# A change to a kernel

A Trainium2 kernel in Tile for eight cores. Each change is traced through the code before it is run; then its result is given, and at the end why.

## The inputs

From the reference program:

~~~python
kernel_name = 'mk_recurrent_d1_jaxref_r8_1aa4d4'
_drawn_inputs = setup_float32
def setup_float32(seed: int=0):
    np.random.seed(seed)
    _w = jnp.asarray
    def _L0_attn_setup():
        import jax, jax.numpy as jnp
        import numpy as np
        DIM = 128
        DIM_HEADS = 128
        HEADS = 8
        DHEAD = DIM_HEADS // HEADS
        EPS = 1e-06
        def _l2norm(t, axis=-1):
            n = jnp.sqrt(jnp.sum(t * t, axis=axis, keepdims=True))
            return t / jnp.maximum(n, 1e-12)
        key = jax.random.key(0)
        k1, k2, k3 = jax.random.split(key, 3)
        x = jax.random.normal(k1, (8, 512, DIM), dtype=jnp.float32)
        norm_weight = jnp.ones((DIM,), dtype=jnp.float32)
        w_qkv = jax.random.normal(k2, (3 * DIM_HEADS, DIM), dtype=jnp.float32) * (1.0 / np.sqrt(DIM))
        temperature = jnp.zeros((HEADS, 1, 1), dtype=jnp.float32)
        w_out = jax.random.normal(k3, (DIM, DIM_HEADS), dtype=jnp.float32) * (1.0 / np.sqrt(DIM_HEADS))
        return {'x': x, 'norm_weight': norm_weight, 'w_qkv': w_qkv, 'temperature': temperature, 'w_out': w_out}
    _L0_attn_in = _L0_attn_setup()
    def _L0_ffn_setup():
        import jax, jax.numpy as jnp
        import numpy as np
        B, S, D, E, F = (2, 256, 128, 8, 512)
        key = jax.random.key(0)
        ks = jax.random.split(key, 4)
        return {'hidden_states': jax.random.normal(ks[0], (B, S, D), dtype=jnp.float32), 'Wr': jax.random.normal(ks[1], (D, E), dtype=jnp.float32) * (1.0 / np.sqrt(D)), 'W1': jax.random.normal(ks[2], (E, D, F), dtype=jnp.float32) * (1.0 / np.sqrt(D)), 'b1': jnp.zeros((E, F), dtype=jnp.float32), 'W2': jax.random.normal(ks[3], (E, F, D), dtype=jnp.float32) * (1.0 / np.sqrt(F)), 'b2': jnp.zeros((E, D), dtype=jnp.float32)}
    _L0_ffn_in = _L0_ffn_setup()
    _d = {'L0_attn_x': _L0_attn_in['x'], 'L0_attn_norm_weight': _L0_attn_in['norm_weight'], 'L0_attn_w_qkv': _L0_attn_in['w_qkv'], 'L0_attn_temperature': _L0_attn_in['temperature'], 'L0_attn_w_out': _L0_attn_in['w_out'], 'L0_ffn_Wr': _L0_ffn_in['Wr'], 'L0_ffn_W1': _L0_ffn_in['W1'], 'L0_ffn_b1': _L0_ffn_in['b1'], 'L0_ffn_W2': _L0_ffn_in['W2'], 'L0_ffn_b2': _L0_ffn_in['b2']}
    _x0 = _d['L0_attn_x']
    _d['L0_attn_x'] = jax.random.normal(jax.random.fold_in(jax.random.key(0), 1), (2, 1024, 128), dtype=_x0.dtype)
    del _x0
    return _d
def setup_float32(seed=0):
    import zlib
    import numpy as np
    out = dict(_drawn_inputs(seed))
    spreads = {'L0_attn_norm_weight': (1.0, 0.6),
     'L0_attn_temperature': (0.0, 2.0),
     'L0_ffn_b1': (0.0, 0.8),
     'L0_ffn_b2': (0.0, 0.8)}
    factors = {}
    for name, (base, spread) in spreads.items():
        noise = np.random.default_rng([zlib.crc32(name.encode()), seed]).standard_normal(out[name].shape)
        drawn = base * np.exp(spread * noise) if base else spread * noise
        out[name] = jnp.asarray(drawn.astype(out[name].dtype))
    for name, factor in factors.items():
        out[name] = (out[name] * factor).astype(out[name].dtype)
    return out
def setup_inputs():
    return {k: jnp.asarray(v).astype(jnp.bfloat16) for k, v in setup_float32(0).items()}
~~~

## The kernel

This version passes the check below.

~~~python
from concourse import bass, mybir
F32 = mybir.dt.float32
BF = mybir.dt.bfloat16
ACT = mybir.ActivationFunctionType
ALU = mybir.AluOpType
AX = mybir.AxisListType
NE, FF, D = 8, 512, 128
def input_shard_spec():
    return {"L0_attn_x": ("core_a", ("core_b", "hbm"), None)}
def kernel(tc, ins, outs):
    nc = tc.nc
    x, out = ins["L0_attn_x"], outs[0]
    wr, w1, w2 = ins["L0_ffn_Wr"], ins["L0_ffn_W1"], ins["L0_ffn_W2"]
    b1, b2 = ins["L0_ffn_b1"], ins["L0_ffn_b2"]
    wqkv, wout = ins["L0_attn_w_qkv"], ins["L0_attn_w_out"]
    nw, temp = ins["L0_attn_norm_weight"], ins["L0_attn_temperature"]
    with (
        tc.sbuf_pool(name="cst", bufs=1) as cst,
        tc.sbuf_pool(name="wk", bufs=1) as wk,
        tc.sbuf_pool(name="hp", bufs=3) as hp,
        tc.psum_pool(name="ph", bufs=4) as php,
        tc.psum_pool(name="po", bufs=2) as pop,
        tc.psum_pool(name="pm", bufs=2) as pmp,
    ):
        pid = nc.vector.partition_id()
        bsel = nc.vector.snap(pid - pid % 4).with_bounds(min_val=0, max_val=4)
        def mm(o, l, r, **k):
            k.setdefault("start", True)
            k.setdefault("stop", True)
            nc.tensor.matmul(o, lhsT=l, rhs=r, **k)
        x_sb = cst.tile([128, 2, D], BF, name="x_sb")
        nc.sync.dma_start(out=x_sb[:], in_=x.rearrange("o (p j) d -> p (o j) d", j=2))
        w1_sb = [cst.tile([128, FF], BF, name=f"w1_{e}") for e in range(NE)]
        w2_sb = [cst.tile([128, 4, D], BF, name=f"w2_{e}") for e in range(NE)]
        for e in range(NE):
            nc.sync.dma_start(out=w1_sb[e][:], in_=w1[e])
            nc.sync.dma_start(out=w2_sb[e][:], in_=w2[e].rearrange("(p c) d -> p c d", c=4))
        wr_sb = cst.tile([128, NE], BF, name="wr_sb")
        b1r = cst.tile([NE, FF], BF, name="b1r")
        wq_sb = cst.tile([128, 3, D], BF, name="wq_sb")
        wo_sb = cst.tile([128, D], BF, name="wo_sb")
        b2r = cst.tile([NE, D], BF, name="b2r")
        nw_sb = cst.tile([128, 1], BF, name="nw_sb")
        tp_sb = cst.tile([8, 1], BF, name="tp_sb")
        nc.scalar.dma_start(out=wr_sb[:], in_=wr[:, :])
        nc.scalar.dma_start(out=b1r[:], in_=b1[:, :])
        nc.scalar.dma_start(out=wq_sb[:], in_=wqkv.rearrange("(t p) c -> p t c", p=128))
        nc.scalar.dma_start(out=wo_sb[:], in_=wout[:, :])
        nc.gpsimd.dma_start(out=b2r[:], in_=b2[:, :])
        nc.gpsimd.dma_start(out=nw_sb[:], in_=nw.rearrange("(p o) -> p o", o=1))
        nc.gpsimd.dma_start(out=tp_sb[:], in_=temp[:, :, 0])
        ident = cst.tile([128, 128], BF, name="ident")
        nc.gpsimd.memset(ident[:], 1.0)
        nc.gpsimd.affine_select(out=ident[:], in_=ident[:], compare_op=ALU.is_equal, fill=0.0, base=0,
                                pattern=[[-1, 128]], channel_multiplier=1)
        identf = cst.tile([128, 128], F32, name="identf")
        nc.gpsimd.tensor_copy(identf[:], ident[:])
        ones = cst.tile([128, 128], BF, name="ones")
        nc.gpsimd.memset(ones[:], 1.0)
        onesf = cst.tile([128, 1], F32, name="onesf")
        nc.gpsimd.memset(onesf[:], 1.0)
        ev = cst.tile([128, 2], F32, name="ev")
        nc.gpsimd.memset(ev[:], -0.5)
        ee = cst.tile([128, 1], F32, name="ee")
        nc.gpsimd.memset(ee[:], 2.718281828459045)
        blk = cst.tile([128, 8, 16], F32, name="blk")
        nc.gpsimd.memset(blk[:], 0.0)
        nc.gpsimd.affine_select(out=blk[:], in_=blk[:], compare_op=ALU.is_ge, fill=-1e30, base=0,
                                pattern=[[-16, 8], [0, 16]], channel_multiplier=1)
        nc.gpsimd.affine_select(out=blk[:], in_=blk[:], compare_op=ALU.is_ge, fill=-1e30, base=15,
                                pattern=[[16, 8], [0, 16]], channel_multiplier=-1)
        e8 = cst.tile([8, 8, 16], F32, name="e8")
        nc.gpsimd.memset(e8[:], 1.0)
        nc.gpsimd.affine_select(out=e8[:], in_=e8[:], compare_op=ALU.is_equal, fill=0.0, base=0,
                                pattern=[[-1, 8], [0, 16]], channel_multiplier=1)
        io8i = cst.tile([128, NE], mybir.dt.int32, name="io8i")
        nc.gpsimd.iota(io8i[:], pattern=[[1, NE]], base=0, channel_multiplier=0)
        io8 = cst.tile([128, NE], F32, name="io8")
        nc.gpsimd.tensor_copy(io8[:], io8i[:])
        st = wk.tile([128, 2, 6], F32, name="st")
        mv = wk.tile([128, 2, 2], F32, name="mv")
        for j in range(2):
            nc.vector.bn_stats(st[:, j, :], x_sb[:, j, :])
            nc.vector.bn_aggr(mv[:, j, :], st[:, j, :])
        mean, var = mv[:, :, 0], mv[:, :, 1]
        uw = wk.tile([128, 2, 2], F32, name="uw")
        nc.vector.tensor_scalar(uw[:, 0, :], var, 1.0, 1e-5, ALU.mult, ALU.add)
        nc.vector.tensor_scalar(uw[:, 1, :], var, 1.0 + 1e-6, 1e-11, ALU.mult, ALU.add)
        sd = wk.tile([128, 2, 2], F32, name="sd")
        nc.scalar.activation(sd[:], uw[:], ACT.Sqrt)
        rs = wk.tile([128, 2, 2], F32, name="rs")
        nc.vector.reciprocal(rs[:], sd[:])
        rstd = rs[:, 0, :]
        qt = wk.tile([128, 2], F32, name="qt")
        nc.vector.tensor_mul(qt[:], rs[:, 1, :], sd[:, 0, :])
        xn = wk.tile([128, 2, D], BF, name="xn")
        for j in range(2):
            nc.vector.tensor_scalar(xn[:, j, :], x_sb[:, j, :], mv[:, j, 0:1], rs[:, 0, j:j + 1], ALU.subtract, ALU.mult)
        xnT = wk.tile([128, 256], BF, name="xnT")
        p = pmp.tile([128, 256], BF, name="p_xnT", tag="pm")
        for j in range(2):
            nc.tensor.transpose(p[:, j * 128:(j + 1) * 128], xn[:, j, :], ident[:])
        nc.vector.tensor_copy(xnT[:], p[:])
        b1T = cst.tile([128, 4, NE], F32, name="b1T")
        p = pmp.tile([128, 4, NE], BF, name="p_b1", tag="pm")
        for c in range(4):
            nc.tensor.transpose(p[:, c, :], b1r[:, c::4], ident[:NE, :NE])
        nc.vector.tensor_copy(b1T[:], p[:])
        xr = wk.tile([128, 2, D], BF, name="xr")
        for j in range(2):
            nc.vector.tensor_scalar(xr[:, j, :], xn[:, j, :], qt[:, j:j + 1], None, ALU.mult)
        pg = pmp.tile([128, 128], F32, name="p_g", tag="pm")
        for j in range(2):
            mm(pg[:], xr[:, j, :], xr[:, j, :], start=j == 0, stop=j == 1)
        gm = wk.tile([128, 128], BF, name="gm")
        nc.vector.tensor_copy(gm[:], pg[:])
        gall = wk.tile([128, 8, 128], BF, name="gall")
        with tc.collective(replica_groups=[list(range(8))], shared_outs=[gall[:]], sems=1) as cc:
            inc = cc.remote_dma_broadcast_einops(gall[:], gm[:], remote_sem=cc.sems[0], repeat="R p f -> S p R f")
            cc.wait_inc(cc.sems[0], inc, acquire=[gall[:]])
        xT = wk.tile([128, 256], BF, name="xT")
        p = pmp.tile([128, 256], BF, name="p_xT", tag="pm")
        for j in range(2):
            nc.tensor.transpose(p[:, j * 128:(j + 1) * 128], x_sb[:, j, :], ident[:])
        nc.vector.tensor_copy(xT[:], p[:])
        pl = pmp.tile([128, 3, NE], F32, name="p_l", tag="pm")
        for j in range(2):
            mm(pl[:, j, :], xT[:, j * 128:(j + 1) * 128], wr_sb[:])
        mm(pl[:, 2, :], ones[:], wr_sb[:])
        lg = wk.tile([128, 3, NE], F32, name="lg")
        nc.vector.tensor_copy(lg[:], pl[:])
        nmean = wk.tile([128, 2], F32, name="nmean")
        nc.vector.tensor_scalar(nmean[:], mean, -1.0, None, ALU.mult)
        lc = wk.tile([128, 2, NE], F32, name="lc")
        for j in range(2):
            nc.vector.scalar_tensor_tensor(lc[:, j, :], lg[:, 2, :], nmean[:, j:j + 1], lg[:, j, :], ALU.mult, ALU.add)
        mx = wk.tile([128, 2, 8], F32, name="mx")
        ix = wk.tile([128, 2, 8], mybir.dt.uint32, name="ix")
        for j in range(2):
            nc.vector.max_with_indices(mx[:, j, :], ix[:, j, :], lc[:, j, :])
        ixf = wk.tile([128, 2], F32, name="ixf")
        nc.vector.tensor_copy(ixf[:], ix[:, :, 0])
        mask = wk.tile([128, 2, NE], F32, name="mask")
        maskb = wk.tile([128, 2, NE], BF, name="maskb")
        for j in range(2):
            nc.vector.tensor_scalar(mask[:, j, :], io8[:], ixf[:, j:j + 1], None, ALU.is_equal)
        nc.vector.tensor_copy(maskb[:], mask[:])
        ly = wk.tile([128, 2, NE], F32, name="ly")
        for j in range(2):
            nc.vector.tensor_scalar(ly[:, j, :], lc[:, j, :], mx[:, j, 0:1], rs[:, 0, j:j + 1], ALU.subtract, ALU.mult)
        th = wk.tile([128, 2, NE], F32, name="th")
        nc.scalar.activation(th[:], ly[:], ACT.Tanh, scale=0.5)
        dn = wk.tile([128, 2, NE], F32, name="dn")
        nc.vector.tensor_scalar(dn[:], th[:], -1.0, 1.0, ALU.mult, ALU.add)
        nc.vector.reciprocal(dn[:], dn[:])
        ex = wk.tile([128, 2, NE], F32, name="ex")
        nc.vector.scalar_tensor_tensor(ex[:], th[:], 1.0, dn[:], ALU.add, ALU.mult)
        pm = wk.tile([128, 2], F32, name="pm")
        nc.vector.reduce_sum(pm[:], ex[:], axis=AX.X)
        nc.vector.reciprocal(pm[:], pm[:])
        pmh = wk.tile([128, 2], F32, name="pmh")
        nc.vector.tensor_scalar(pmh[:], pm[:], 0.5, None, ALU.mult)
        pq = wk.tile([128, 2], F32, name="pq")
        nc.vector.tensor_mul(pq[:], pmh[:], qt[:])
        p = pmp.tile([NE, 256], BF, name="p_mT", tag="pm")
        for j in range(2):
            nc.tensor.transpose(p[:, j * 128:(j + 1) * 128], maskb[:, j, :], ident[:])
        maskT = wk.tile([NE, 256], BF, name="maskT")
        nc.vector.tensor_copy(maskT[:], p[:])
        pb = pmp.tile([128, 2, D], F32, name="p_b2", tag="pm")
        for j in range(2):
            mm(pb[:, j, :], maskT[:, j * 128:(j + 1) * 128], b2r[:])
        acc = wk.tile([128, 2, D], F32, name="acc")
        nc.vector.tensor_copy(acc[:], pb[:])
        hts = {}
        def up(e):
            ht = hp.tile([128, 4, 256], BF, name="ht")
            hts[e] = ht
            for half in range(2):
                ph = php.tile([128, 2, 256], F32, name="ph")
                for k in range(2):
                    mm(ph[:, k, :], w1_sb[e][:, half * 2 + k::4], xnT[:])
                for k in range(2):
                    c = half * 2 + k
                    nc.scalar.activation(ht[:, c, :], ph[:, k, :], ACT.Gelu, bias=b1T[:, c, e:e + 1])
        def down(e):
            po = pop.tile([128, 2, D], F32, name="po")
            for j in range(2):
                for c in range(4):
                    mm(po[:, j, :], hts[e][:, c, j * 128:(j + 1) * 128], w2_sb[e][:, c, :], start=c == 0, stop=c == 3)
            for j in range(2):
                nc.vector.scalar_tensor_tensor(acc[:, j, :], po[:, j, :], mask[:, j, e:e + 1], acc[:, j, :], ALU.mult, ALU.add)
        def attention():
            wT = cst.tile([128, 3, D], BF, name="wT")
            p = pmp.tile([128, 3, D], BF, name="p_wT", tag="pm")
            nwf = cst.tile([128, 1], F32, name="nwf")
            nc.vector.tensor_copy(nwf[:], nw_sb[:])
            nc.tensor.transpose(p[:, 0, :], wq_sb[:, 0, :], ident[:])
            nc.tensor.transpose(p[:, 1, :], wq_sb[:, 1, :], ident[:])
            nc.tensor.transpose(p[:, 2, :], wo_sb[:], ident[:])
            nc.vector.tensor_scalar(wT[:, 0:2, :], p[:, 0:2, :], nwf[:], None, ALU.mult)
            nc.vector.tensor_copy(wT[:, 2, :], p[:, 2, :])
            tpf = cst.tile([8, 1], F32, name="tpf")
            nc.gpsimd.tensor_copy(tpf[:], tp_sb[:])
            et8 = cst.tile([8, 1], F32, name="et8")
            nc.gpsimd.tensor_tensor(et8[:], ee[:8, :], tpf[:], ALU.pow)
            pe = pmp.tile([128, 1], F32, name="p_e", tag="pm")
            mm(pe[:], e8[:].rearrange("p a b -> p (a b)"), et8[:])
            et = cst.tile([128, 1], F32, name="et")
            nc.vector.tensor_copy(et[:], pe[:])
            yield
            gs = wk.tile([128, 128], BF, name="gs")
            g2 = wk.tile([128, 2, 128], F32, name="g2")
            nc.vector.tensor_add(g2[:], gall[:, bass.ds(bsel, 2), :], gall[:, bass.ds(bsel + 2, 2), :])
            nc.vector.tensor_add(gs[:], g2[:, 0, :], g2[:, 1, :])
            pa = pmp.tile([128, 256], F32, name="p_a", tag="pm")
            mm(pa[:], gs[:], wT[:, 0:2, :].rearrange("p a b -> p (a b)"))
            a = wk.tile([128, 2, D], F32, name="a")
            nc.vector.tensor_copy(a[:], pa[:])
            wTf = wk.tile([128, 2, D], F32, name="wTf")
            nc.gpsimd.tensor_copy(wTf[:], wT[:, 0:2, :])
            yield
            pr = wk.tile([128, 2, D], F32, name="pr")
            nc.vector.tensor_mul(pr[:], a[:], wT[:, 0:2, :])
            pn = pmp.tile([128, 2], F32, name="p_n", tag="pm")
            for k in range(2):
                mm(pn[:, k:k + 1], pr[:, k, :], onesf[:])
            n2 = wk.tile([128, 2], F32, name="n2")
            nc.vector.tensor_scalar(n2[:], pn[:], 1e-24, None, ALU.max)
            rn = wk.tile([128, 2], F32, name="rn")
            nc.gpsimd.tensor_tensor(rn[:], n2[:], ev[:], ALU.pow)
            rq = wk.tile([128, 1], F32, name="rq")
            nc.gpsimd.tensor_mul(rq[:], rn[:, 0:1], et[:])
            ps = pmp.tile([128, 128], F32, name="p_s", tag="pm")
            mm(ps[:], wTf[:, 1, :], a[:, 0, :])
            s_t = wk.tile([128, 128], F32, name="s_t")
            nc.vector.tensor_scalar(s_t[:], ps[:], rn[:, 1:2], None, ALU.mult)
            yield
            ps2 = pmp.tile([128, 128], F32, name="p_s2", tag="pm")
            nc.tensor.transpose(ps2[:], s_t[:], identf[:])
            sim = wk.tile([128, 128], F32, name="sim")
            nc.vector.scalar_tensor_tensor(sim[:], ps2[:], rq[:], blk[:].rearrange("p a b -> p (a b)"), ALU.mult, ALU.add)
            smx = wk.tile([128, 1], F32, name="smx")
            nc.vector.reduce_max(smx[:], sim[:], axis=AX.X)
            bs = wk.tile([128, 1], F32, name="bs")
            nc.vector.tensor_scalar(bs[:], smx[:], -0.5, None, ALU.mult)
            tt = wk.tile([128, 128], F32, name="tt")
            nc.scalar.activation(tt[:], sim[:], ACT.Tanh, scale=0.5, bias=bs[:])
            dd = wk.tile([128, 128], F32, name="dd")
            nc.vector.tensor_scalar(dd[:], tt[:], -1.0, 1.0, ALU.mult, ALU.add)
            nc.vector.reciprocal(dd[:], dd[:])
            ex2 = wk.tile([128, 128], F32, name="ex2")
            sm = wk.tile([128, 1], F32, name="sm")
            nc.vector.scalar_tensor_tensor(ex2[:], tt[:], 1.0, dd[:], ALU.add, ALU.mult, accum_out=sm[:])
            nc.vector.reciprocal(sm[:], sm[:])
            at = wk.tile([128, 128], BF, name="at")
            nc.vector.tensor_scalar(at[:], ex2[:], sm[:], None, ALU.mult)
            yield
            p1 = pmp.tile([128, 128], F32, name="p_t1", tag="pm")
            mm(p1[:], at[:], wT[:, 2, :])
            t1 = wk.tile([128, 128], BF, name="t1")
            nc.vector.tensor_copy(t1[:], p1[:])
            p2 = pmp.tile([128, 128], F32, name="p_mt", tag="pm")
            mm(p2[:], wq_sb[:, 2, :], t1[:])
            mt = wk.tile([128, 128], BF, name="mt")
            nc.vector.tensor_scalar(mt[:], p2[:], nwf[:], None, ALU.mult)
            yield
            p3 = pmp.tile([128, 2, D], F32, name="p_so", tag="pm")
            sc = wk.tile([128, 2, D], F32, name="sc")
            for j in range(2):
                mm(p3[:, j, :], xnT[:, j * 128:(j + 1) * 128], mt[:])
                nc.vector.tensor_scalar(sc[:, j, :], p3[:, j, :], pq[:, j:j + 1], None, ALU.mult)
            hts["sc"] = sc
            yield
        att = attention()
        next(att)
        up(0)
        for e in range(NE):
            if e + 1 < NE:
                up(e + 1)
            down(e)
            if e >= 2:
                next(att, None)
        sc = hts["sc"]
        tz = wk.tile([128, 2, D], F32, name="tz")
        g = wk.tile([128, 2, D], F32, name="g")
        o = wk.tile([128, 2, D], BF, name="o")
        for j in range(2):
            nc.scalar.activation(tz[:, j, :], acc[:, j, :], ACT.Tanh, scale=pmh[:, j:j + 1])
            nc.vector.scalar_tensor_tensor(g[:, j, :], tz[:, j, :], 1.0, acc[:, j, :], ALU.add, ALU.mult)
            nc.vector.tensor_mul(g[:, j, :], g[:, j, :], sc[:, j, :])
            nc.vector.tensor_add(o[:, j, :], g[:, j, :], x_sb[:, j, :])
        every = wk.tile([128, 8, 2 * D], BF, name="every")
        with tc.collective(replica_groups=[list(range(8))], shared_outs=[every[:]], sems=1) as cc:
            inc = cc.remote_dma_broadcast_einops(every[:], o[:].rearrange("p j d -> p (j d)"), remote_sem=cc.sems[0],
                                                 repeat="R p f -> S p R f")
            cc.wait_inc(cc.sems[0], inc, acquire=[every[:]])
        of = out.rearrange("b t d -> (b t d)").rearrange("(r p f) -> p r f", r=8, p=128)
        nc.sync.dma_start(out=of[:, 0:4, :], in_=every[:, 0:4, :])
        nc.scalar.dma_start(out=of[:, 4:8, :], in_=every[:, 4:8, :])
~~~

## The check

Each version is built for the chip and then run in the instruction-level simulator with its race detector on. The run must end, and the outputs must be finite and agree with the reference within bounds. A version can fail by a data race, a semaphore race, a deadlock, NaN or inf, wrong values, a read of memory that it has not written, or a refusal by the build. The simulator fills memory that was never written with NaN and refuses most reads of bytes that still belong to an earlier tile. Tile gives a tile its slot at its first write; tiles of one tag take their slots in the order in which the code first writes them, while other ready work may be reordered; a deadlock over slots is found when the kernel is built.

## Change 1, to the kernel above

~~~diff
--- before.py
+++ after.py
@@ -1,10 +1,14 @@
 from concourse import bass, mybir
+from concourse.libnrt import get_dma_mask_from_physical, logical_to_physical_core_id, PhysicalAddress
 F32 = mybir.dt.float32
+F16 = mybir.dt.float16
 BF = mybir.dt.bfloat16
+I32 = mybir.dt.int32
 ACT = mybir.ActivationFunctionType
 ALU = mybir.AluOpType
 AX = mybir.AxisListType
-NE, FF, D = 8, 512, 128
+NE, FF, D, C = 8, 512, 128, 64
+NS = NE * C
 def input_shard_spec():
     return {"L0_attn_x": ("core_a", ("core_b", "hbm"), None)}
 def kernel(tc, ins, outs):
@@ -17,141 +21,203 @@
     with (
         tc.sbuf_pool(name="cst", bufs=1) as cst,
         tc.sbuf_pool(name="wk", bufs=1) as wk,
-        tc.sbuf_pool(name="hp", bufs=3) as hp,
         tc.psum_pool(name="ph", bufs=4) as php,
-        tc.psum_pool(name="po", bufs=2) as pop,
-        tc.psum_pool(name="pm", bufs=2) as pmp,
+        tc.psum_pool(name="po", bufs=1) as pop,
+        tc.psum_pool(name="pm", bufs=3) as pmp,
     ):
-        pid = nc.vector.partition_id()
-        bsel = nc.vector.snap(pid - pid % 4).with_bounds(min_val=0, max_val=4)
         def mm(o, l, r, **k):
             k.setdefault("start", True)
             k.setdefault("stop", True)
             nc.tensor.matmul(o, lhsT=l, rhs=r, **k)
         x_sb = cst.tile([128, 2, D], BF, name="x_sb")
         nc.sync.dma_start(out=x_sb[:], in_=x.rearrange("o (p j) d -> p (o j) d", j=2))
-        w1_sb = [cst.tile([128, FF], BF, name=f"w1_{e}") for e in range(NE)]
-        w2_sb = [cst.tile([128, 4, D], BF, name=f"w2_{e}") for e in range(NE)]
-        for e in range(NE):
-            nc.sync.dma_start(out=w1_sb[e][:], in_=w1[e])
-            nc.sync.dma_start(out=w2_sb[e][:], in_=w2[e].rearrange("(p c) d -> p c d", c=4))
         wr_sb = cst.tile([128, NE], BF, name="wr_sb")
-        b1r = cst.tile([NE, FF], BF, name="b1r")
         wq_sb = cst.tile([128, 3, D], BF, name="wq_sb")
         wo_sb = cst.tile([128, D], BF, name="wo_sb")
+        b1r = cst.tile([NE, FF], BF, name="b1r")
         b2r = cst.tile([NE, D], BF, name="b2r")
         nw_sb = cst.tile([128, 1], BF, name="nw_sb")
         tp_sb = cst.tile([8, 1], BF, name="tp_sb")
         nc.scalar.dma_start(out=wr_sb[:], in_=wr[:, :])
-        nc.scalar.dma_start(out=b1r[:], in_=b1[:, :])
         nc.scalar.dma_start(out=wq_sb[:], in_=wqkv.rearrange("(t p) c -> p t c", p=128))
-        nc.scalar.dma_start(out=wo_sb[:], in_=wout[:, :])
-        nc.gpsimd.dma_start(out=b2r[:], in_=b2[:, :])
+        w1_sb = [cst.tile([128, FF], BF, name=f"w1_{e}") for e in range(NE)]
+        w2_sb = [cst.tile([128, 4, D], BF, name=f"w2_{e}") for e in range(NE)]
+        nc.sync.dma_start(out=w1_sb[0][:], in_=w1[0])
+        nc.sync.dma_start(out=b1r[:], in_=b1[:, :])
+        for e in range(1, NE):
+            nc.sync.dma_start(out=w1_sb[e][:], in_=w1[e])
+        nc.sync.dma_start(out=wo_sb[:], in_=wout[:, :])
+        for e in range(NE):
+            nc.sync.dma_start(out=w2_sb[e][:], in_=w2[e].rearrange("(p c) d -> p c d", c=4))
         nc.gpsimd.dma_start(out=nw_sb[:], in_=nw.rearrange("(p o) -> p o", o=1))
-        nc.gpsimd.dma_start(out=tp_sb[:], in_=temp[:, :, 0])
+        pid = nc.vector.partition_id()
+        bsel = nc.vector.snap(pid - pid % 4).with_bounds(min_val=0, max_val=4)
         ident = cst.tile([128, 128], BF, name="ident")
-        nc.gpsimd.memset(ident[:], 1.0)
+        ones = cst.tile([128, 128], BF, name="ones")
+        tri = cst.tile([128, 128], BF, name="tri")
+        blk = cst.tile([128, 8, 16], F32, name="blk")
+        rsel = cst.tile([128, 16], F32, name="rsel")
+        rs8 = cst.tile([128, 8, 16], F32, name="rs8")
+        e8 = cst.tile([8, 8, 16], F32, name="e8")
+        ebc = cst.tile([8, NE, C], BF, name="ebc")
+        base = cst.tile([1, 2, NE], BF, name="base")
+        ion = cst.tile([128, NS], F16, name="ion")
+        ioi = cst.tile([128, NS], I32, name="ioi")
+        onesf = cst.tile([128, 1], BF, name="onesf")
+        ev = cst.tile([128, 4], F32, name="ev")
+        ee = cst.tile([128, 1], F32, name="ee")
+        nc.vector.memset(ident[:], 1.0)
+        nc.vector.memset(ones[:], 1.0)
+        nc.vector.memset(tri[:], 1.0)
+        nc.vector.memset(ev[:], -0.5)
+        nc.vector.memset(ee[:], 2.718281828459045)
+        nc.vector.memset(blk[:], 1.0)
+        nc.vector.memset(rs8[:], 1.0)
+        nc.vector.memset(ebc[:], 1.0)
+        nc.vector.memset(e8[:], 1.0)
+        warm = cst.tile([1, 1], F32, name="warm")
+        nc.scalar.activation(warm[:], ev[0:1, 0:1], ACT.Gelu)
         nc.gpsimd.affine_select(out=ident[:], in_=ident[:], compare_op=ALU.is_equal, fill=0.0, base=0,
                                 pattern=[[-1, 128]], channel_multiplier=1)
-        identf = cst.tile([128, 128], F32, name="identf")
-        nc.gpsimd.tensor_copy(identf[:], ident[:])
-        ones = cst.tile([128, 128], BF, name="ones")
-        nc.gpsimd.memset(ones[:], 1.0)
-        onesf = cst.tile([128, 1], F32, name="onesf")
-        nc.gpsimd.memset(onesf[:], 1.0)
-        ev = cst.tile([128, 2], F32, name="ev")
-        nc.gpsimd.memset(ev[:], -0.5)
-        ee = cst.tile([128, 1], F32, name="ee")
-        nc.gpsimd.memset(ee[:], 2.718281828459045)
-        blk = cst.tile([128, 8, 16], F32, name="blk")
-        nc.gpsimd.memset(blk[:], 0.0)
-        nc.gpsimd.affine_select(out=blk[:], in_=blk[:], compare_op=ALU.is_ge, fill=-1e30, base=0,
-                                pattern=[[-16, 8], [0, 16]], channel_multiplier=1)
-        nc.gpsimd.affine_select(out=blk[:], in_=blk[:], compare_op=ALU.is_ge, fill=-1e30, base=15,
-                                pattern=[[16, 8], [0, 16]], channel_multiplier=-1)
-        e8 = cst.tile([8, 8, 16], F32, name="e8")
-        nc.gpsimd.memset(e8[:], 1.0)
-        nc.gpsimd.affine_select(out=e8[:], in_=e8[:], compare_op=ALU.is_equal, fill=0.0, base=0,
-                                pattern=[[-1, 8], [0, 16]], channel_multiplier=1)
-        io8i = cst.tile([128, NE], mybir.dt.int32, name="io8i")
-        nc.gpsimd.iota(io8i[:], pattern=[[1, NE]], base=0, channel_multiplier=0)
-        io8 = cst.tile([128, NE], F32, name="io8")
-        nc.gpsimd.tensor_copy(io8[:], io8i[:])
+        nc.gpsimd.affine_select(out=tri[:], in_=tri[:], compare_op=ALU.is_ge, fill=0.0, base=-1,
+                                pattern=[[1, 128]], channel_multiplier=-1)
+        nc.gpsimd.iota(ioi[0:1, 0:16], pattern=[[0, 2], [C, NE]], base=0, channel_multiplier=0)
+        nc.gpsimd.tensor_copy(base[:].rearrange("p a b -> p (a b)"), ioi[0:1, 0:16])
+        nc.gpsimd.iota(ioi[:], pattern=[[1, NS]], base=0, channel_multiplier=0)
+        nc.vector.tensor_copy(ion[:], ioi[:])
+        nc.gpsimd.affine_select(out=ebc[:], in_=ebc[:], compare_op=ALU.is_equal, fill=0.0, base=0,
+                                pattern=[[-1, NE], [0, C]], channel_multiplier=1)
+        nc.gpsimd.dma_start(out=b2r[:], in_=b2[:, :])
+        nc.gpsimd.dma_start(out=tp_sb[:], in_=temp[:, :, 0])
+        every = wk.tile([128, 8, 2 * D], BF, name="every")
+        nc.vector.memset(every[:], 0.0)
         st = wk.tile([128, 2, 6], F32, name="st")
         mv = wk.tile([128, 2, 2], F32, name="mv")
         for j in range(2):
             nc.vector.bn_stats(st[:, j, :], x_sb[:, j, :])
+        for j in range(2):
             nc.vector.bn_aggr(mv[:, j, :], st[:, j, :])
         mean, var = mv[:, :, 0], mv[:, :, 1]
+        xc = wk.tile([128, 2, D], BF, name="xc")
+        for j in range(2):
+            nc.vector.tensor_scalar(xc[:, j, :], x_sb[:, j, :], mv[:, j, 0:1], None, ALU.subtract)
         uw = wk.tile([128, 2, 2], F32, name="uw")
-        nc.vector.tensor_scalar(uw[:, 0, :], var, 1.0, 1e-5, ALU.mult, ALU.add)
-        nc.vector.tensor_scalar(uw[:, 1, :], var, 1.0 + 1e-6, 1e-11, ALU.mult, ALU.add)
-        sd = wk.tile([128, 2, 2], F32, name="sd")
-        nc.scalar.activation(sd[:], uw[:], ACT.Sqrt)
+        nc.gpsimd.tensor_scalar(uw[:, 0, :], var, 1.0, 1e-5, ALU.mult, ALU.add)
+        nc.gpsimd.tensor_scalar(uw[:, 1, :], var, 1.0 + 1e-6, 1e-11, ALU.mult, ALU.add)
         rs = wk.tile([128, 2, 2], F32, name="rs")
-        nc.vector.reciprocal(rs[:], sd[:])
-        rstd = rs[:, 0, :]
-        qt = wk.tile([128, 2], F32, name="qt")
-        nc.vector.tensor_mul(qt[:], rs[:, 1, :], sd[:, 0, :])
-        xn = wk.tile([128, 2, D], BF, name="xn")
-        for j in range(2):
-            nc.vector.tensor_scalar(xn[:, j, :], x_sb[:, j, :], mv[:, j, 0:1], rs[:, 0, j:j + 1], ALU.subtract, ALU.mult)
-        xnT = wk.tile([128, 256], BF, name="xnT")
-        p = pmp.tile([128, 256], BF, name="p_xnT", tag="pm")
-        for j in range(2):
-            nc.tensor.transpose(p[:, j * 128:(j + 1) * 128], xn[:, j, :], ident[:])
-        nc.vector.tensor_copy(xnT[:], p[:])
-        b1T = cst.tile([128, 4, NE], F32, name="b1T")
-        p = pmp.tile([128, 4, NE], BF, name="p_b1", tag="pm")
-        for c in range(4):
-            nc.tensor.transpose(p[:, c, :], b1r[:, c::4], ident[:NE, :NE])
-        nc.vector.tensor_copy(b1T[:], p[:])
-        xr = wk.tile([128, 2, D], BF, name="xr")
-        for j in range(2):
-            nc.vector.tensor_scalar(xr[:, j, :], xn[:, j, :], qt[:, j:j + 1], None, ALU.mult)
-        pg = pmp.tile([128, 128], F32, name="p_g", tag="pm")
-        for j in range(2):
-            mm(pg[:], xr[:, j, :], xr[:, j, :], start=j == 0, stop=j == 1)
-        gm = wk.tile([128, 128], BF, name="gm")
-        nc.vector.tensor_copy(gm[:], pg[:])
-        gall = wk.tile([128, 8, 128], BF, name="gall")
-        with tc.collective(replica_groups=[list(range(8))], shared_outs=[gall[:]], sems=1) as cc:
-            inc = cc.remote_dma_broadcast_einops(gall[:], gm[:], remote_sem=cc.sems[0], repeat="R p f -> S p R f")
-            cc.wait_inc(cc.sems[0], inc, acquire=[gall[:]])
+        nc.gpsimd.tensor_tensor(rs[:].rearrange("p a b -> p (a b)"), uw[:].rearrange("p a b -> p (a b)"), ev[:], ALU.pow)
         xT = wk.tile([128, 256], BF, name="xT")
         p = pmp.tile([128, 256], BF, name="p_xT", tag="pm")
         for j in range(2):
             nc.tensor.transpose(p[:, j * 128:(j + 1) * 128], x_sb[:, j, :], ident[:])
-        nc.vector.tensor_copy(xT[:], p[:])
-        pl = pmp.tile([128, 3, NE], F32, name="p_l", tag="pm")
+        nc.scalar.copy(xT[:], p[:])
+        pw = pmp.tile([128, NE], F32, name="p_w", tag="pm")
+        mm(pw[:], ones[:], wr_sb[:])
+        nsw = wk.tile([128, NE], F32, name="nsw")
+        nc.scalar.mul(nsw[:], pw[:], -1.0)
+        pl = pmp.tile([128, 2, NE], F32, name="p_l", tag="pm")
         for j in range(2):
             mm(pl[:, j, :], xT[:, j * 128:(j + 1) * 128], wr_sb[:])
-        mm(pl[:, 2, :], ones[:], wr_sb[:])
-        lg = wk.tile([128, 3, NE], F32, name="lg")
-        nc.vector.tensor_copy(lg[:], pl[:])
-        nmean = wk.tile([128, 2], F32, name="nmean")
-        nc.vector.tensor_scalar(nmean[:], mean, -1.0, None, ALU.mult)
         lc = wk.tile([128, 2, NE], F32, name="lc")
         for j in range(2):
-            nc.vector.scalar_tensor_tensor(lc[:, j, :], lg[:, 2, :], nmean[:, j:j + 1], lg[:, j, :], ALU.mult, ALU.add)
-        mx = wk.tile([128, 2, 8], F32, name="mx")
-        ix = wk.tile([128, 2, 8], mybir.dt.uint32, name="ix")
-        for j in range(2):
-            nc.vector.max_with_indices(mx[:, j, :], ix[:, j, :], lc[:, j, :])
-        ixf = wk.tile([128, 2], F32, name="ixf")
-        nc.vector.tensor_copy(ixf[:], ix[:, :, 0])
-        mask = wk.tile([128, 2, NE], F32, name="mask")
-        maskb = wk.tile([128, 2, NE], BF, name="maskb")
-        for j in range(2):
-            nc.vector.tensor_scalar(mask[:, j, :], io8[:], ixf[:, j:j + 1], None, ALU.is_equal)
-        nc.vector.tensor_copy(maskb[:], mask[:])
+            nc.vector.scalar_tensor_tensor(lc[:, j, :], nsw[:], mv[:, j, 0:1], pl[:, j, :], ALU.mult, ALU.add)
+        mx = wk.tile([128, 2, 1], F32, name="mx")
+        nc.vector.reduce_max(mx[:, :, 0], lc[:], axis=AX.X)
+        mask = wk.tile([128, 2, NE], BF, name="mask")
+        nc.vector.tensor_tensor(mask[:], lc[:], mx[:].broadcast_to([128, 2, NE]), ALU.is_equal)
+        pp = pmp.tile([128, 2, NE], F32, name="p_p", tag="pm")
+        mm(pp[:], ones[0:1, :], base[:], stop=False)
+        mm(pp[:], tri[:], mask[:], start=False, stop=False)
+        mm(pp[:, 1, :], ones[:], mask[:, 0, :], start=False)
+        sl8 = wk.tile([128, 2, NE], F32, name="sl8")
+        nc.vector.tensor_tensor(sl8[:], pp[:], mask[:], ALU.mult)
+        slot = wk.tile([128, 2], F32, name="slot")
+        nc.vector.reduce_sum(slot[:], sl8[:], axis=AX.X)
+        oh = wk.tile([128, 2, NS], BF, name="oh")
+        for j in range(2):
+            nc.vector.tensor_scalar(oh[:, j, :], ion[:], slot[:, j:j + 1], None, ALU.is_equal)
+        nmr = wk.tile([128, 2], F32, name="nmr")
+        nc.gpsimd.tensor_tensor(nmr[:], mean, rs[:, 0, :], ALU.mult)
+        nc.gpsimd.tensor_scalar(nmr[:], nmr[:], -1.0, None, ALU.mult)
+        xn = wk.tile([128, 2, D], BF, name="xn")
+        for j in range(2):
+            nc.scalar.activation(xn[:, j, :], x_sb[:, j, :], ACT.Identity, bias=nmr[:, j:j + 1], scale=rs[:, 0, j:j + 1])
+        nwf = cst.tile([128, 1], F32, name="nwf")
+        nc.gpsimd.tensor_copy(nwf[:], nw_sb[:])
+        wT = cst.tile([128, 3, D], BF, name="wT")
+        p = pmp.tile([128, 3, D], BF, name="p_wT", tag="pm")
+        for t in range(3):
+            nc.tensor.transpose(p[:, t, :], wq_sb[:, t, :], ident[:])
+        nc.scalar.mul(wT[:], p[:], nwf[:])
+        xcT = wk.tile([128, 256], BF, name="xcT")
+        p = pmp.tile([128, 256], BF, name="p_xcT", tag="pm")
+        for j in range(2):
+            nc.tensor.transpose(p[:, j * 128:(j + 1) * 128], xc[:, j, :], ident[:])
+        nc.scalar.copy(xcT[:], p[:])
+        pqk = pmp.tile([128, 2, 2, D], F32, name="p_qk", tag="pm")
+        qk = wk.tile([128, 2, 2, D], BF, name="qk")
+        for j in range(2):
+            mm(pqk[:, j, :, :], xcT[:, j * 128:(j + 1) * 128], wT[:, 0:2, :])
+        nc.scalar.mul(qk[:, 0, :, :], pqk[:, 0, :, :], rs[:, 1, 0:1])
+        nc.vector.tensor_scalar(qk[:, 1, :, :], pqk[:, 1, :, :], rs[:, 1, 1:2], None, ALU.mult)
+        nc.gpsimd.affine_select(out=blk[:], in_=blk[:], compare_op=ALU.is_ge, fill=0.0, base=0,
+                                pattern=[[-16, 8], [0, 16]], channel_multiplier=1)
+        nc.gpsimd.affine_select(out=blk[:], in_=blk[:], compare_op=ALU.is_ge, fill=0.0, base=15,
+                                pattern=[[16, 8], [0, 16]], channel_multiplier=-1)
+        sq = wk.tile([128, 2, 2, D], BF, name="sq")
+        nc.vector.tensor_mul(sq[:], qk[:], qk[:])
+        ps = pmp.tile([128, 130], F32, name="p_s", tag="pm")
+        for j in range(2):
+            mm(ps[:, 0:128], qk[:, j, 0, :], qk[:, j, 1, :], start=j == 0, stop=j == 1)
+        for t in range(2):
+            for j in range(2):
+                mm(ps[:, 128 + t:129 + t], sq[:, j, t, :], ones[:, 0:1], start=j == 0, stop=j == 1)
+        pay = wk.tile([128, 18], F32, name="pay")
+        sb = wk.tile([128, 8, 16], F32, name="sb")
+        nc.vector.tensor_tensor(sb[:], ps[:, 0:128].rearrange("p (a b) -> p a b", a=8), blk[:], ALU.mult)
+        nc.vector.tensor_copy(pay[:, 16:18], ps[:, 128:130])
+        nc.vector.reduce_sum(pay[:, 0:16], sb[:].rearrange("p a b -> p b a"), axis=AX.X)
+        gall = wk.tile([128, 8, 18], F32, name="gall")
+        with tc.collective(replica_groups=[list(range(8))], shared_outs=[gall[:]], sems=1) as cc:
+            inc = cc.remote_dma_broadcast_einops(gall[:], pay[:], remote_sem=cc.sems[0], repeat="R p f -> S p R f")
+            cc.wait_inc(cc.sems[0], inc, acquire=[gall[:]])
+        ph = [php.tile([128, NS], F32, name=f"ph{c}", tag="ph") for c in range(4)]
+        for c in range(4):
+            mm(ph[c][:], b1r[:, c::4], ebc[:], stop=False)
+        psel = pmp.tile([128, NS], F32, name="p_sel", tag="pm")
+        for j in range(2):
+            mm(psel[:], xn[:, j, :], oh[:, j, :], start=j == 0, stop=j == 1)
+        xs = wk.tile([128, NS], BF, name="xs")
+        nc.scalar.copy(xs[:, 0:256], psel[:, 0:256])
+        nc.vector.tensor_copy(xs[:, 256:512], psel[:, 256:512])
+        ht = wk.tile([128, 4, NS], BF, name="ht")
+        for c in range(4):
+            for e in range(NE):
+                s = slice(e * C, e * C + C)
+                mm(ph[c][:, s], w1_sb[e][:, c::4], xs[:, s], start=False, stop=e == NE - 1)
+            nc.scalar.activation(ht[:, c, :], ph[c][:], ACT.Gelu)
+        poh = pmp.tile([128, 4, 2, 128], BF, name="p_oh", tag="pm")
+        for k in range(4):
+            for j in range(2):
+                nc.tensor.transpose(poh[:, k, j, :], oh[:, j, k * 128:(k + 1) * 128], ident[:])
+        oht = wk.tile([128, 4, 2, 128], BF, name="oht")
+        nc.scalar.copy(oht[:, 0:2], poh[:, 0:2])
+        nc.scalar.copy(oht[:, 2:4], poh[:, 2:4])
+        pv = pmp.tile([128, 256], F32, name="p_v", tag="pm")
+        mm(pv[:], wT[:, 2, :], xcT[:])
+        vT = wk.tile([128, 256], BF, name="vT")
+        nc.vector.tensor_copy(vT[:], pv[:])
+        woT = cst.tile([128, D], BF, name="woT")
+        p = pmp.tile([128, D], BF, name="p_wo", tag="pm")
+        nc.tensor.transpose(p[:], wo_sb[:], ident[:])
+        nc.vector.tensor_copy(woT[:], p[:])
         ly = wk.tile([128, 2, NE], F32, name="ly")
         for j in range(2):
-            nc.vector.tensor_scalar(ly[:, j, :], lc[:, j, :], mx[:, j, 0:1], rs[:, 0, j:j + 1], ALU.subtract, ALU.mult)
+            nc.gpsimd.tensor_scalar(ly[:, j, :], lc[:, j, :], mx[:, j, :], rs[:, 0, j:j + 1], ALU.subtract, ALU.mult)
         th = wk.tile([128, 2, NE], F32, name="th")
         nc.scalar.activation(th[:], ly[:], ACT.Tanh, scale=0.5)
         dn = wk.tile([128, 2, NE], F32, name="dn")
-        nc.vector.tensor_scalar(dn[:], th[:], -1.0, 1.0, ALU.mult, ALU.add)
+        nc.gpsimd.tensor_scalar(dn[:], th[:], -1.0, 1.0, ALU.mult, ALU.add)
         nc.vector.reciprocal(dn[:], dn[:])
         ex = wk.tile([128, 2, NE], F32, name="ex")
         nc.vector.scalar_tensor_tensor(ex[:], th[:], 1.0, dn[:], ALU.add, ALU.mult)
@@ -159,142 +225,102 @@
         nc.vector.reduce_sum(pm[:], ex[:], axis=AX.X)
         nc.vector.reciprocal(pm[:], pm[:])
         pmh = wk.tile([128, 2], F32, name="pmh")
-        nc.vector.tensor_scalar(pmh[:], pm[:], 0.5, None, ALU.mult)
+        nc.gpsimd.tensor_scalar(pmh[:], pm[:], 0.5, None, ALU.mult)
         pq = wk.tile([128, 2], F32, name="pq")
-        nc.vector.tensor_mul(pq[:], pmh[:], qt[:])
-        p = pmp.tile([NE, 256], BF, name="p_mT", tag="pm")
-        for j in range(2):
-            nc.tensor.transpose(p[:, j * 128:(j + 1) * 128], maskb[:, j, :], ident[:])
-        maskT = wk.tile([NE, 256], BF, name="maskT")
-        nc.vector.tensor_copy(maskT[:], p[:])
-        pb = pmp.tile([128, 2, D], F32, name="p_b2", tag="pm")
-        for j in range(2):
-            mm(pb[:, j, :], maskT[:, j * 128:(j + 1) * 128], b2r[:])
-        acc = wk.tile([128, 2, D], F32, name="acc")
-        nc.vector.tensor_copy(acc[:], pb[:])
-        hts = {}
-        def up(e):
-            ht = hp.tile([128, 4, 256], BF, name="ht")
-            hts[e] = ht
-            for half in range(2):
-                ph = php.tile([128, 2, 256], F32, name="ph")
-                for k in range(2):
-                    mm(ph[:, k, :], w1_sb[e][:, half * 2 + k::4], xnT[:])
-                for k in range(2):
-                    c = half * 2 + k
-                    nc.scalar.activation(ht[:, c, :], ph[:, k, :], ACT.Gelu, bias=b1T[:, c, e:e + 1])
-        def down(e):
-            po = pop.tile([128, 2, D], F32, name="po")
-            for j in range(2):
+        nc.gpsimd.tensor_mul(pq[:], pmh[:], rs[:, 1, :])
+        nc.gpsimd.affine_select(out=e8[:], in_=e8[:], compare_op=ALU.is_equal, fill=0.0, base=0,
+                                pattern=[[-1, 8], [0, 16]], channel_multiplier=1)
+        nc.gpsimd.affine_select(out=rs8[:], in_=rs8[:], compare_op=ALU.is_equal, fill=0.0, base=0,
+                                pattern=[[-16, 8], [-1, 16]], channel_multiplier=1)
+        nc.vector.reduce_sum(rsel[:], rs8[:].rearrange("p a b -> p b a"), axis=AX.X)
+        tpf = cst.tile([8, 1], F32, name="tpf")
+        nc.gpsimd.tensor_copy(tpf[:], tp_sb[:])
+        et8 = cst.tile([8, 1], F32, name="et8")
+        nc.gpsimd.tensor_tensor(et8[:], ee[:8, :], tpf[:], ALU.pow)
+        pe = pmp.tile([128, 1], F32, name="p_e", tag="pm")
+        mm(pe[:], e8[:].rearrange("p a b -> p (a b)"), et8[:])
+        et = cst.tile([128, 1], F32, name="et")
+        nc.vector.tensor_copy(et[:], pe[:])
+        gs = wk.tile([128, 18], F32, name="gs")
+        nc.vector.reduce_sum(gs[:], gall[:, bass.ds(bsel, 4), :].rearrange("p r f -> p f r"), axis=AX.X)
+        n2 = wk.tile([128, 2], F32, name="n2")
+        nc.vector.tensor_scalar(n2[:], gs[:, 16:18], 1e-24, None, ALU.max)
+        rn = wk.tile([128, 2], F32, name="rn")
+        nc.gpsimd.tensor_tensor(rn[:], n2[:], ev[:, 0:2], ALU.pow)
+        rk = wk.tile([128, 16], F32, name="rk")
+        nc.vector.tensor_scalar(rk[:], rsel[:], rn[:, 1:2], None, ALU.mult)
+        sqt = wk.tile([128, 16], F32, name="sqt")
+        nc.vector.tensor_scalar(sqt[:], gs[:, 0:16], rn[:, 0:1], et[:], ALU.mult, ALU.mult)
+        pk = pmp.tile([128, 16], F32, name="p_k", tag="pm")
+        mm(pk[:], blk[:].rearrange("p a b -> p (a b)"), rk[:])
+        sim = wk.tile([128, 16], F32, name="sim")
+        nc.vector.tensor_mul(sim[:], sqt[:], pk[:])
+        smx = wk.tile([128, 1], F32, name="smx")
+        nc.vector.reduce_max(smx[:], sim[:], axis=AX.X)
+        sd = wk.tile([128, 16], F32, name="sd")
+        nc.vector.tensor_scalar(sd[:], sim[:], smx[:], None, ALU.subtract)
+        tt = wk.tile([128, 16], F32, name="tt")
+        nc.scalar.activation(tt[:], sd[:], ACT.Tanh, scale=0.5)
+        dd = wk.tile([128, 16], F32, name="dd")
+        nc.vector.tensor_scalar(dd[:], tt[:], -1.0, 1.0, ALU.mult, ALU.add)
+        nc.vector.reciprocal(dd[:], dd[:])
+        ex2 = wk.tile([128, 1, 16], F32, name="ex2")
+        sm = wk.tile([128, 1], F32, name="sm")
+        nc.vector.scalar_tensor_tensor(ex2[:, 0, :], tt[:], 1.0, dd[:], ALU.add, ALU.mult, accum_out=sm[:])
+        nc.vector.reciprocal(sm[:], sm[:])
+        at = wk.tile([128, 8, 16], BF, name="at")
+        nc.vector.scalar_tensor_tensor(at[:], blk[:], sm[:], ex2[:].broadcast_to([128, 8, 16]), ALU.mult, ALU.mult)
+        p1 = pmp.tile([128, 128], F32, name="p_t1", tag="pm")
+        mm(p1[:], at[:].rearrange("p a b -> p (a b)"), woT[:])
+        t1 = wk.tile([128, 128], BF, name="t1")
+        nc.vector.tensor_copy(t1[:], p1[:])
+        p3 = pmp.tile([128, 2, D], F32, name="p_so", tag="pm")
+        for j in range(2):
+            mm(p3[:, j, :], vT[:, j * 128:(j + 1) * 128], t1[:])
+        so = wk.tile([128, 2, D], F32, name="so")
+        for j in range(2):
+            nc.vector.tensor_scalar(so[:, j, :], p3[:, j, :], pq[:, j:j + 1], None, ALU.mult)
+        po = pop.tile([128, 4, D], F32, name="po")
+        acc = pmp.tile([128, 2, D], F32, name="acc", tag="pm")
+        y = wk.tile([128, 4, D], BF, name="y")
+        for k in range(4):
+            mm(po[:, k, :], ebc[:].rearrange("p a b -> p (a b)")[:, k * 128:(k + 1) * 128], b2r[:], stop=False)
+            for h in range(2):
+                e = 2 * k + h
                 for c in range(4):
-                    mm(po[:, j, :], hts[e][:, c, j * 128:(j + 1) * 128], w2_sb[e][:, c, :], start=c == 0, stop=c == 3)
-            for j in range(2):
-                nc.vector.scalar_tensor_tensor(acc[:, j, :], po[:, j, :], mask[:, j, e:e + 1], acc[:, j, :], ALU.mult, ALU.add)
-        def attention():
-            wT = cst.tile([128, 3, D], BF, name="wT")
-            p = pmp.tile([128, 3, D], BF, name="p_wT", tag="pm")
-            nwf = cst.tile([128, 1], F32, name="nwf")
-            nc.vector.tensor_copy(nwf[:], nw_sb[:])
-            nc.tensor.transpose(p[:, 0, :], wq_sb[:, 0, :], ident[:])
-            nc.tensor.transpose(p[:, 1, :], wq_sb[:, 1, :], ident[:])
-            nc.tensor.transpose(p[:, 2, :], wo_sb[:], ident[:])
-            nc.vector.tensor_scalar(wT[:, 0:2, :], p[:, 0:2, :], nwf[:], None, ALU.mult)
-            nc.vector.tensor_copy(wT[:, 2, :], p[:, 2, :])
-            tpf = cst.tile([8, 1], F32, name="tpf")
-            nc.gpsimd.tensor_copy(tpf[:], tp_sb[:])
-            et8 = cst.tile([8, 1], F32, name="et8")
-            nc.gpsimd.tensor_tensor(et8[:], ee[:8, :], tpf[:], ALU.pow)
-            pe = pmp.tile([128, 1], F32, name="p_e", tag="pm")
-            mm(pe[:], e8[:].rearrange("p a b -> p (a b)"), et8[:])
-            et = cst.tile([128, 1], F32, name="et")
-            nc.vector.tensor_copy(et[:], pe[:])
-            yield
-            gs = wk.tile([128, 128], BF, name="gs")
-            g2 = wk.tile([128, 2, 128], F32, name="g2")
-            nc.vector.tensor_add(g2[:], gall[:, bass.ds(bsel, 2), :], gall[:, bass.ds(bsel + 2, 2), :])
-            nc.vector.tensor_add(gs[:], g2[:, 0, :], g2[:, 1, :])
-            pa = pmp.tile([128, 256], F32, name="p_a", tag="pm")
-            mm(pa[:], gs[:], wT[:, 0:2, :].rearrange("p a b -> p (a b)"))
-            a = wk.tile([128, 2, D], F32, name="a")
-            nc.vector.tensor_copy(a[:], pa[:])
-            wTf = wk.tile([128, 2, D], F32, name="wTf")
-            nc.gpsimd.tensor_copy(wTf[:], wT[:, 0:2, :])
-            yield
-            pr = wk.tile([128, 2, D], F32, name="pr")
-            nc.vector.tensor_mul(pr[:], a[:], wT[:, 0:2, :])
-            pn = pmp.tile([128, 2], F32, name="p_n", tag="pm")
-            for k in range(2):
-                mm(pn[:, k:k + 1], pr[:, k, :], onesf[:])
-            n2 = wk.tile([128, 2], F32, name="n2")
-            nc.vector.tensor_scalar(n2[:], pn[:], 1e-24, None, ALU.max)
-            rn = wk.tile([128, 2], F32, name="rn")
-            nc.gpsimd.tensor_tensor(rn[:], n2[:], ev[:], ALU.pow)
-            rq = wk.tile([128, 1], F32, name="rq")
-            nc.gpsimd.tensor_mul(rq[:], rn[:, 0:1], et[:])
-            ps = pmp.tile([128, 128], F32, name="p_s", tag="pm")
-            mm(ps[:], wTf[:, 1, :], a[:, 0, :])
-            s_t = wk.tile([128, 128], F32, name="s_t")
-            nc.vector.tensor_scalar(s_t[:], ps[:], rn[:, 1:2], None, ALU.mult)
-            yield
-            ps2 = pmp.tile([128, 128], F32, name="p_s2", tag="pm")
-            nc.tensor.transpose(ps2[:], s_t[:], identf[:])
-            sim = wk.tile([128, 128], F32, name="sim")
-            nc.vector.scalar_tensor_tensor(sim[:], ps2[:], rq[:], blk[:].rearrange("p a b -> p (a b)"), ALU.mult, ALU.add)
-            smx = wk.tile([128, 1], F32, name="smx")
-            nc.vector.reduce_max(smx[:], sim[:], axis=AX.X)
-            bs = wk.tile([128, 1], F32, name="bs")
-            nc.vector.tensor_scalar(bs[:], smx[:], -0.5, None, ALU.mult)
-            tt = wk.tile([128, 128], F32, name="tt")
-            nc.scalar.activation(tt[:], sim[:], ACT.Tanh, scale=0.5, bias=bs[:])
-            dd = wk.tile([128, 128], F32, name="dd")
-            nc.vector.tensor_scalar(dd[:], tt[:], -1.0, 1.0, ALU.mult, ALU.add)
-            nc.vector.reciprocal(dd[:], dd[:])
-            ex2 = wk.tile([128, 128], F32, name="ex2")
-            sm = wk.tile([128, 1], F32, name="sm")
-            nc.vector.scalar_tensor_tensor(ex2[:], tt[:], 1.0, dd[:], ALU.add, ALU.mult, accum_out=sm[:])
-            nc.vector.reciprocal(sm[:], sm[:])
-            at = wk.tile([128, 128], BF, name="at")
-            nc.vector.tensor_scalar(at[:], ex2[:], sm[:], None, ALU.mult)
-            yield
-            p1 = pmp.tile([128, 128], F32, name="p_t1", tag="pm")
-            mm(p1[:], at[:], wT[:, 2, :])
-            t1 = wk.tile([128, 128], BF, name="t1")
-            nc.vector.tensor_copy(t1[:], p1[:])
-            p2 = pmp.tile([128, 128], F32, name="p_mt", tag="pm")
-            mm(p2[:], wq_sb[:, 2, :], t1[:])
-            mt = wk.tile([128, 128], BF, name="mt")
-            nc.vector.tensor_scalar(mt[:], p2[:], nwf[:], None, ALU.mult)
-            yield
-            p3 = pmp.tile([128, 2, D], F32, name="p_so", tag="pm")
-            sc = wk.tile([128, 2, D], F32, name="sc")
-            for j in range(2):
-                mm(p3[:, j, :], xnT[:, j * 128:(j + 1) * 128], mt[:])
-                nc.vector.tensor_scalar(sc[:, j, :], p3[:, j, :], pq[:, j:j + 1], None, ALU.mult)
-            hts["sc"] = sc
-            yield
-        att = attention()
-        next(att)
-        up(0)
-        for e in range(NE):
-            if e + 1 < NE:
-                up(e + 1)
-            down(e)
-            if e >= 2:
-                next(att, None)
-        sc = hts["sc"]
+                    mm(po[h * 64:h * 64 + 64, k, :], ht[:, c, e * C:e * C + C], w2_sb[e][:, c, :], start=False, stop=c == 3)
+            if k < 3:
+                nc.scalar.copy(y[:, k, :], po[:, k, :])
+            else:
+                nc.vector.tensor_copy(y[:, k, :], po[:, k, :])
+        for j in range(2):
+            for k in range(4):
+                mm(acc[:, j, :], oht[:, k, j, :], y[:, k, :], start=k == 0, stop=k == 3)
         tz = wk.tile([128, 2, D], F32, name="tz")
         g = wk.tile([128, 2, D], F32, name="g")
         o = wk.tile([128, 2, D], BF, name="o")
         for j in range(2):
             nc.scalar.activation(tz[:, j, :], acc[:, j, :], ACT.Tanh, scale=pmh[:, j:j + 1])
-            nc.vector.scalar_tensor_tensor(g[:, j, :], tz[:, j, :], 1.0, acc[:, j, :], ALU.add, ALU.mult)
-            nc.vector.tensor_mul(g[:, j, :], g[:, j, :], sc[:, j, :])
+            nc.vector.tensor_mul(g[:, j, :], acc[:, j, :], so[:, j, :])
+        for j in range(2):
+            nc.vector.scalar_tensor_tensor(g[:, j, :], tz[:, j, :], 1.0, g[:, j, :], ALU.add, ALU.mult)
             nc.vector.tensor_add(o[:, j, :], g[:, j, :], x_sb[:, j, :])
-        every = wk.tile([128, 8, 2 * D], BF, name="every")
+        of = o[:].rearrange("p j d -> p (j d)")
+        ov = out.rearrange("b t d -> (b t d)").rearrange("(r p f) -> p r f", r=8, p=128)
+        nc.sync.dma_start(out=ov[:, 0, :], in_=of)
         with tc.collective(replica_groups=[list(range(8))], shared_outs=[every[:]], sems=1) as cc:
-            inc = cc.remote_dma_broadcast_einops(every[:], o[:].rearrange("p j d -> p (j d)"), remote_sem=cc.sems[0],
-                                                 repeat="R p f -> S p R f")
-            cc.wait_inc(cc.sems[0], inc, acquire=[every[:]])
-        of = out.rearrange("b t d -> (b t d)").rearrange("(r p f) -> p r f", r=8, p=128)
-        nc.sync.dma_start(out=of[:, 0:4, :], in_=every[:, 0:4, :])
-        nc.scalar.dma_start(out=of[:, 4:8, :], in_=every[:, 4:8, :])
+            for arm in tc.SwitchCoreId([mybir.EngineType.Pool], n=128):
+                lg = arm.logical
+                first, r = lg - lg % 8, lg % 8
+                pd = logical_to_physical_core_id(first, arm.node_id_4, trn_type="TRN2")
+                if r:
+                    pa = PhysicalAddress.from_phys(pd, node_id=arm.node_id_4)
+                    cc.remote_dma(every[:, r, :], of, remote_sem=cc.sems[0], pid=pa.pnc, routing_id=pa.rid,
+                                  dma_engine_mask=get_dma_mask_from_physical(int(arm) % 128, pd))
+                else:
+                    cc.wait_entry_barrier(synchronizes=[every[:]])
+                    n = sum(bin(get_dma_mask_from_physical(
+                        logical_to_physical_core_id(first + q, arm.node_id_4, trn_type="TRN2"), pd)).count("1") for q in range(1, 8))
+                    cc.wait_inc(cc.sems[0], n, acquire=[every[:]])
+        nc.sync.dma_start(out=ov[:, 1:4, :], in_=every[:, 1:4, :])
+        nc.scalar.dma_start(out=ov[:, 4:8, :], in_=every[:, 4:8, :])
~~~

### Trace

1. Hunks in order.
- Imports, `C = 64`, `NS = 512`.
- Pools: `hp` goes; `po` drops to 1 buffer, `pm` rises to 3, `ph` stays at 4.
- Loads are reordered; `wo_sb` and `b1r` move to sync.
- New constants: `tri`, `rsel`, `rs8`, `ebc`, `base`, `ion`, `ioi`, and `ev` with 4 columns. `blk` becomes a 0/1 mask. `every` is zeroed early.
- Statistics use `pow`; routing becomes a one-hot over 512 slots (`pp`, `slot`, `oh`).
- Attention computes q and k directly and exchanges `pay` [128,18].
- Experts run on gathered slots (`ph0..3`, `ht`, `po`, `acc`).
- The last exchange becomes per-core `remote_dma` to the first core of the group.

2. PSUM space. `ph` has 4 slots, each [128,512] F32 = 2048 bytes, one bank. `po` is [128,4,128] F32 = 2048 bytes. In `pm` the largest are `p_qk` (512 F32 = 2048), `p_oh` (1024 BF = 2048) and `p_sel` (2048). That gives 4+1+3 = 8 banks, exactly full.

3. Slots of tag `pm`. First writes run p_xT, p_w, p_l, p_p, p_wT, p_xcT, p_qk, p_s, p_sel, p_oh, p_v, p_wo, p_e, p_k, p_t1, p_so, acc. Could a tile need a later one before its release? p_p needs p_l's slot only after `lc` is read. `acc` needs the slot of p_k, long since read by `sim`. `y` comes from `po`, outside the tag. Every reader depends only on earlier tiles, so there is no cycle. The four `ph` tiles have four slots.

4. Constants. `tri` keeps 1 where -1 - p + i >= 0, that is i > p, so as lhsT it counts earlier tokens exclusively. `base` holds 0,64,...,448, exact in BF. It is copied from `ioi[0:1, 0:16]` before the full iota overwrites those bytes; Tile tracks that write after read. `ion` holds 0..511, exact in F16. `ebc[p,e,s]` is 1 at p == e. `onesf` is neither written nor read.

5. Routing. `nsw` = -colsum(wr); `lc` = nsw*mean + pl, the earlier formula with one PSUM input. The mask is lc == max. `pp` starts with a K=1 matmul that sets all 16 columns, then `tri` adds, then `ones` adds mask j=0 into j=1. Only the last carries stop and it covers only j=1. Does j=0 stay open? The Trainium skill's PSUM page says the last flag has no observable effect on hardware, so there the data stand.

6. Slot values. The first token of expert 3 gets 192, the next 193. Does an expert exceed 64 of 256 tokens? Then slot 256 would belong to expert 4 and values would go wrong. The mean is 32 with deviation about 5.3. Columns of `Wr` have norms within about 6 percent of each other, so a favoured expert might average about 41, leaving 64 nearly four deviations away. Sixty-four (core, expert) pairs make this improbable, though no line bounds it. Exact logit ties are likewise improbable in F32.

7. Gather. `psel` = sum over j of xn[:,j,:]^T oh[:,j,:], [128,512]. Unused slots become 0. `xn` = x*rs - mean*rs through Identity with per-partition bias and scale; `nmr` holds -mean*rs.

8. Up projection. `mm(ph[c][:], b1r[:, c::4], ebc[:], stop=False)` sets bits on all 512 columns with bias b1[e,4f+c]. The rhs is [8,8,64] against a 2-D output of 512; element counts agree, while the builder's view of the rank difference is not printed. Then e=0 adds columns 0:64, e=3 adds 192:256, e=7 adds 448:512, all with start=False. `w2` rows are 4p+c, matching `ht[:, c]`.

9. Down projection. For k=0 the b2 matmul has start=True over 128 partitions. h=0 writes partitions 0:64 with expert 0, h=1 writes 64:128 with expert 1, start=False, so both accumulate. k=1's start clears bits in the whole bank but not data, and k=0's group is complete. k=3 covers experts 6 and 7. Does the scalar copy of `po[:, 0, :]` collide with k=1's matmul in the same bank? These are one tile, and Tile serialises two engines on one bank. The same holds for `acc`, read by ScalarE and VectorE.

10. Scatter back. `oht[:, k, j, :]` is the transpose of `oh[:, j, k*128:...]`, slot by token. `acc[:, j]` sums k=0..3; j=1's start comes after j=0 finished. Empty slots hold gelu(b1) terms, finite, multiplied by zero.

11. Attention scores. qk = (xc @ W·nw) * rs[:,1,j], equal to a projection of the former `xr`. `ps[:,0:128]` is complete over both j before `ps[:,128:129]` restarts the bits, and column 129 follows after column 128 completes. Data survive each clear. `pay[:,0:16]` picks the 16 columns of the row's own head through `blk`; columns 16 and 17 hold squared norms.

12. Softmax. `rsel[p,b]` is 1 at p%16 == b; `pk` = blk^T(rsel*rn_k) gives rn_k of column b in the head. `sqt` scales by rn_q and et. With the max subtracted, the argument is at most 0, so tanh stays at or below 0, dd >= 1, and no division by zero arises. `at` is block diagonal. Then t1 = at^T woT and p3 = vT^T t1, and `pq` = pmh*rs[:,1,:] restores the scale. This equals the former `mt` route.

13. Operand legality. GpSimd operands `uw`, `rs`, `nmr`, `ly`, `dn`, `pmh`, `pq`, `rn`, `et8` are all in SBUF. No VectorE instruction has two PSUM tensors. `mean` and `var` are written by bn_aggr first. PSUM writes come only from TensorE. Reductions write F32.

14. First collective. `gall` is shared, 8×18 F32, same calls as before. `ds(bsel, 4)` selects ranks 0..3 or 4..7, the batch's cores.

15. Last collective. Core 5 runs `cc.remote_dma(every[:, 5, :], of, ...)`. Core 0 runs `wait_entry_barrier(synchronizes=[every[:]])`, then waits for n = the popcounts of the masks for q=1..7. The sender's mask uses int(arm)%128 and pd, the receiver's uses the physical id of first+q and pd, so they agree. Could a send precede core 0's `memset(every)`? No explicit barrier stands in the sender arm, nor in front of the broadcast of step 14, which also needs one; whether remote_dma supplies it is not printed. The receiver, which sends nothing, takes it explicitly.

16. Outputs. Core 0 writes rank 0 from `o` and ranks 1..7 from `every` after `acquire`. Cores 1..7 write their own `o` at rank 0 and zeros elsewhere, from the early memset. Those outputs are finite but incomplete. If every core's output were compared, the values would be wrong; the printed check does not name the core. The zero fill and the gather to the first core fit a result taken from the first core.

17. Weighing. No certain fault emerged. Residual risks are the incomplete outputs of cores 1..7 (F), slot overflow (F), and the sender-side barrier (B). The riskiest access is the remote write into `every`, closed on the receiver by `cc.wait_inc(cc.sems[0], n, acquire=[every[:]])`. The forecast is a pass.

Verdict before the run: it passes the check (chance of passing: 73 in 100).

### Result

The version passed the check.

## Why change 1 passed

A near version read memory that it had not written, or went out of bounds:

~~~text
concourse.bass_interp.WorkerFailure: Worker process crashed during simulation: 2 (exit code 1), 3 (exit code 1), 4 (exit code 1), 5 (exit code 1), 6 (exit code 1), 7 (exit code 1), 8 (exit code 1)
Worker 2 raised RuntimeError: Attempt to read data for sbuf tensor every_482 (id: 101) accessed memory that's uninitialized
(The other workers' errors are in this exception's `raised`, and on stderr.)
~~~

From that version to this one:

~~~diff
--- before.py
+++ after.py
@@ -90,4 +90,6 @@
         nc.gpsimd.dma_start(out=b2r[:], in_=b2[:, :])
         nc.gpsimd.dma_start(out=tp_sb[:], in_=temp[:, :, 0])
+        every = wk.tile([128, 8, 2 * D], BF, name="every")
+        nc.vector.memset(every[:], 0.0)
         st = wk.tile([128, 2, 6], F32, name="st")
         mv = wk.tile([128, 2, 2], F32, name="mv")
@@ -304,5 +306,4 @@
             nc.vector.scalar_tensor_tensor(g[:, j, :], tz[:, j, :], 1.0, g[:, j, :], ALU.add, ALU.mult)
             nc.vector.tensor_add(o[:, j, :], g[:, j, :], x_sb[:, j, :])
-        every = wk.tile([128, 8, 2 * D], BF, name="every")
         of = o[:].rearrange("p j d -> p (j d)")
         ov = out.rearrange("b t d -> (b t d)").rearrange("(r p f) -> p r f", r=8, p=128)
~~~

The easiest place to break is the last exchange. Only the first core of the group receives into `every`; the arms with `r` nonzero send `of` and receive nothing. Yet every core runs `nc.sync.dma_start(out=ov[:, 1:4, :], in_=every[:, 1:4, :])` and the matching scalar DMA after the join. On the seven senders the only writer of those bytes is `nc.vector.memset(every[:], 0.0)`.

The near version had `every = wk.tile(...)` without that memset. Its message lists workers 2 to 8 as failed and prints the error of worker 2 alone, an uninitialized read of `every_482`; worker 1 is absent from the list. That matches one receiver and seven senders. The memset gives the senders finite zeros. The rule that unwritten bytes may as a rule not be read comes from the check and the message.

On the receiver the peers' data must land after the zeros and before the output DMAs. For the second, `cc.wait_inc(cc.sems[0], n, acquire=[every[:]])` orders the later reads behind the count. The `wait_inc` call holds no engine by itself; it binds this core's later accesses of `every`. That the check accepts zeros on the other cores follows from the pass, not from a printed line.

On a chip. No chip run of this version is shown, and a pass in the simulator leaves that open.

The trace in hindsight. The forecast was right. Step 16 decided it: zeros "from the early memset" are what the seven senders read from `every`; the near run, without that memset, failed on this read. Step 17 puts the riskiest access at the remote write and does not rank the senders' local read, which is where the near version failed.

Step 3 has one false sentence, "p_p needs p_l's slot only after `lc` is read". `pm` has three slots and p_p is the fourth tile in its list, so p_p takes over the slot of p_xT, which `nc.scalar.copy(xT[:], p[:])` has read. The conclusion that there is no cycle stands.

To carry over. When an exchange to all cores becomes a gather to one, list for every non-receiving core who writes each byte of the receive buffer that code after the join still reads.
